# A change to a kernel

A Trainium2 kernel in Tile for eight cores. Each change is traced through the code before it is run; then its result is given, and at the end why.

## The inputs

From the reference program:

~~~python
kernel_name = 'mk_decoder_postln_d1_seqx_r8_f05ee3'
~~~

The reference program's inputs, by name, type and shape, before any split over the cores:

~~~text
x: bfloat16 [8, 128, 256]
ctx_2048: bfloat16 [8, 128, 256]
L0_attn_ln_g: bfloat16 [256]
L0_attn_ln_b: bfloat16 [256]
L0_attn_Wq: bfloat16 [256, 256]
L0_attn_bq: bfloat16 [256]
L0_attn_Wk: bfloat16 [256, 256]
L0_attn_bk: bfloat16 [256]
L0_attn_Wv: bfloat16 [256, 256]
L0_attn_bv: bfloat16 [256]
L0_attn_Wo: bfloat16 [256, 256]
L0_attn_bo: bfloat16 [256]
L0_xattn_ssm_kernel: bfloat16 [16, 256]
L0_xattn_D: bfloat16 [16]
L0_ffn_W_q: bfloat16 [256, 128]
L0_ffn_keys: bfloat16 [2, 64, 64]
L0_ffn_down_embed: bfloat16 [512, 256]
L0_ffn_up_embed: bfloat16 [512, 256]
L0_ffn_gate_w: bfloat16 [256, 1024]
L0_ffn_up_w: bfloat16 [256, 1024]
L0_ffn_down_w: bfloat16 [1024, 256]
~~~

## The kernel

This version passes the check below.

~~~python
import concourse.bass as bass
from concourse import mybir
from concourse.replica_groups import get_dma_mask_from_physical, logical_to_physical_core_id
BF = mybir.dt.bfloat16
F32 = mybir.dt.float32
ALU = mybir.AluOpType
ACT = mybir.ActivationFunctionType
AX = mybir.AxisListType
POOL = mybir.EngineType.Pool
SP = mybir.EngineType.SP
EPS = 1e-5
NEG = -1e30
BIG = 3e38
GROUP = [list(range(8))]
EIGHT = ('hbm', 'core_b', 'core_a')
BITS = tuple({"core_a": 2, "core_b": 1, "hbm": 0}[a] for a in EIGHT)
LN_EXP = "natural_log_exp_and_others"
SILU = "silu_and_others"
def input_shard_spec():
    return {
        "x": (EIGHT, None, None),
        "ctx_2048": (EIGHT, None, None),
        "L0_ffn_keys": (EIGHT[0], None, None),
    }
STORES = ((4,), (1, 3), (5, 6, 7), (2,))
def _bits(mask):
    return bin(mask).count("1")
def _batch(rank):
    return sum(((rank >> k) & 1) << (2 - j) for j, k in enumerate(BITS))
def _rank(batch):
    return sum(((batch >> (2 - j)) & 1) << k for j, k in enumerate(BITS))
def _phys(base, rank):
    return logical_to_physical_core_id(base + rank)
def kernel(tc, ins, outs):
    nc = tc.nc
    out = outs[0]
    ins = {k: v[:] for k, v in ins.items()}
    with (
        tc.sbuf_pool(name="sb", bufs=1) as sb,
        tc.tile_pool(name="dr", bufs=1, space=bass.MemoryType.DRAM) as dr,
        tc.psum_pool(name="ps", bufs=1) as ps,
    ):
        rcv = sb.tile([128, 2, 72], F32, name="rcv")
        gat = [sb.tile([128, len(g), 256], BF, name="gat%d" % k) for k, g in enumerate(STORES)]
        with tc.collective(replica_groups=GROUP, shared_outs=[rcv[:]] + [g[:] for g in gat], sems=1 + len(STORES)) as cc:
            with tc.manual_schedule():
                _body(tc, nc, ins, out, sb, dr, ps, rcv, gat, cc)
def _body(tc, nc, ins, out, sb, dr, ps, rcv, gat, cc):
    V, A, P, T, S = nc.vector, nc.scalar, nc.gpsimd, nc.tensor, nc.sync
    def bank(k, shape=(128, 512), dt=F32, name=None):
        return ps.tile(list(shape), dt, tag="b%d" % k, bufs=1, name=name)
    def mm(o, l, r, start, stop):
        T.matmul(o, lhsT=l, rhs=r, start=start, stop=stop, skip_group_check=True)
    def new(shape, dt, name):
        return sb.tile(list(shape), dt, name=name)
    def row(ap):
        return ap.rearrange("(o d) -> o d", o=1)
    A.preload_act_table_set(LN_EXP)
    x = new([128, 256], BF, "x")
    S.dma_start(out=x[:], in_=ins["x"][0])
    ctx = new([128, 256], BF, "ctx")
    S.dma_start(out=ctx[:], in_=ins["ctx_2048"][0])
    kpad = new([16, 384], BF, "kpad")
    V.memset(kpad[:], 0.0)
    S.dma_start(out=kpad[:, 128:384], in_=ins["L0_xattn_ssm_kernel"])
    brow = new([128, 2, 256], BF, "brow")
    V.memset(brow[:], 0.0)
    cols = new([128, 3, 2], BF, "cols")
    def column(eng, k, key):
        with nc.allow_non_contiguous_dma(reason="tiny vectors"):
            eng.dma_start(out=cols[:, k], in_=ins["L0_attn_" + key].rearrange("(c p) -> p c", p=128))
    def weight(name, n, key):
        t = new([128, 2, n], BF, name)
        S.dma_start(out=t[:], in_=ins[key].rearrange("(c p) n -> p c n", p=128))
        return t
    def rows(name, n, key):
        t = new([128, n, 256], BF, name)
        S.dma_start(out=t[:], in_=ins[key].rearrange("(c p) n -> p c n", p=128))
        return t
    column(S, 0, "ln_g")
    column(S, 1, "ln_b")
    wq = weight("wq", 256, "L0_attn_Wq")
    wk = weight("wk", 256, "L0_attn_Wk")
    S.dma_start(out=brow[0:1, 1], in_=row(ins["L0_attn_bk"]))
    wv = weight("wv", 256, "L0_attn_Wv")
    vec = new([1, 256], BF, "vec")
    S.dma_start(out=vec[:], in_=row(ins["L0_attn_bv"]))
    wo = new([128, 2, 256], BF, "wo")
    for c in range(2):
        S.dma_start(out=wo[:, c], in_=ins["L0_attn_Wo"].rearrange("(b i r) n -> i b r n", i=2, r=64)[c])
    column(S, 2, "bo")
    wr = weight("wr", 128, "L0_ffn_W_q")
    de = rows("de", 4, "L0_ffn_down_embed")
    kdram = dr.tile([16, 384], BF, name="kdram")
    toep = [new([128, 8, 256], BF, "toep%d" % g) for g in range(2)]
    kd = kdram[:]
    def toeplitz(g):
        S.dma_start(
            out=toep[g][:],
            in_=bass.AP(tensor=kd.tensor, offset=kd.offset + 1 + g * 8 * 384, ap=[[1, 128], [384, 8], [1, 256]]),
        )
    ident = new([128, 128], BF, "ident")
    V.memset(ident[:], 1.0)
    cmq = new([128, 128], BF, "cmq")
    V.memset(cmq[:], 0.0)
    warm = new([128, 512], BF, "warm")
    V.memset(warm[:], 0.0)
    cmk = new([128, 128], BF, "cmk")
    V.memset(cmk[:], BIG)
    ones = new([128, 128], BF, "ones")
    V.memset(ones[:], 1.0)
    eps_t = new([128, 1], F32, "eps_t")
    V.memset(eps_t[:], EPS)
    P.affine_select(out=ident[:], in_=ident[:], pattern=[[-1, 128]], compare_op=ALU.is_equal, fill=0.0, base=0, channel_multiplier=1)
    P.affine_select(out=cmq[:], in_=cmq[:], pattern=[[-1, 128]], compare_op=ALU.is_ge, fill=NEG, base=0, channel_multiplier=1)
    dvec = new([16, 1], BF, "dvec")
    P.dma_start(out=dvec[:], in_=ins["L0_xattn_D"].rearrange("(p o) -> p o", o=1))
    P.dma_start(out=brow[0:1, 0], in_=row(ins["L0_attn_bq"]))
    perm = new([128, 128], BF, "perm")
    P.tensor_copy(perm.rearrange("p (i h) -> p i h", h=16), ident.rearrange("p (h i) -> p i h", i=8))
    P.affine_select(out=cmk[:], in_=cmk[:], pattern=[[1, 128]], compare_op=ALU.is_ge, fill=0.0, base=0, channel_multiplier=-1)
    P.tensor_tensor(kpad[:, 128:129], kpad[:, 128:129], dvec[:], ALU.add)
    P.dma_start(out=kdram[:], in_=kpad[:])
    def ln_scale(st, n):
        mv = new([128, 2], F32, "mv" + n)
        V.bn_aggr(out=mv[:], in_=st)
        lg = new([128, 1], F32, "lg" + n)
        A.activation(out=lg[:], in_=mv[:, 1:2], func=ACT.Ln, bias=eps_t[:], scale=1.0)
        rs = new([128, 1], F32, "rs" + n)
        A.activation(out=rs[:], in_=lg[:], func=ACT.Exp, scale=-0.5)
        return mv, rs
    def sub_mean(dst, src, mv):
        V.tensor_scalar(out=dst, in0=src, scalar1=mv[:, 0:1], scalar2=None, op0=ALU.subtract)
    def times(eng, dst, src, s):
        eng.tensor_scalar(out=dst, in0=src, scalar1=s, scalar2=None, op0=ALU.mult)
    def causal_bias(t):
        mm(t[:], ident[:], cmq[:].rearrange("p (o k) -> p o k", o=1).broadcast_to([128, 4, 128]), True, False)
    def keep_warm(t, n):
        mm(t, warm[:, 0:128], warm[:, 0:n], False, False)
    warm_ps = bank(5, name="warm_ps")
    for k in range(2):
        mm(warm_ps[:], warm[:, 0:128], warm[:], True, True)
    st0 = new([128, 6], F32, "st0")
    V.bn_stats(out=st0[:], in_=x[:])
    mv0, rs0 = ln_scale(st0[:], "0")
    xc = new([128, 256], BF, "xc")
    sub_mean(xc[:], x[:], mv0)
    ctxr = new([128, 2, 128], BF, "ctxr")
    cx = ctx[:]
    V.tensor_copy(ctxr[:], bass.AP(tensor=cx.tensor, offset=cx.offset + 127, ap=[list(cx.ap[0]), [128, 2], [-1, 128]]))
    dg0 = new([128, 128], BF, "dg0")
    times(V, dg0[:], ident[:], rs0[:])
    s_t = [bank(i, name="s%d" % i) for i in range(4)]
    for i in range(4):
        causal_bias(s_t[i])
    xt_ps = [bank(k, (128, 128), name="xt_ps%d" % k) for k in (4, 6)]
    for c in range(2):
        mm(xt_ps[c][:], xc[:, c * 128:(c + 1) * 128], dg0[:], True, True)
    kc_ps = bank(7, (128, 2, 128), name="kc_ps")
    for m in range(2):
        mm(kc_ps[:, m], ctxr[:, m], perm[:], m == 0, m == 1)
    keep_warm(s_t[3][:, 0:256], 256)
    sel4 = new([128, 4], F32, "sel4")
    V.tensor_reduce(out=sel4[:], in_=ident.rearrange("p (i r) -> p r i", i=4)[:, 0:4, :], axis=AX.X, op=ALU.max)
    colf = new([128, 2, 2], F32, "colf")
    V.tensor_copy(colf[:], cols[:, 0:2])
    xt = new([128, 2, 128], BF, "xt")
    V.tensor_scalar(out=xt[:, 0], in0=xt_ps[0][:], scalar1=colf[:, 0, 0:1], scalar2=colf[:, 1, 0:1], op0=ALU.mult, op1=ALU.add)
    A.activation(out=xt[:, 1], in_=xt_ps[1][:], func=ACT.Identity, scale=colf[:, 0, 1:2], bias=colf[:, 1, 1:2])
    pm = new([128, 2], F32, "pm")
    V.tensor_reduce(out=pm[:], in_=ident.rearrange("p (i a d) -> p a i d", i=4, a=2), axis=AX.XY, op=ALU.max)
    vaug = new([128, 16, 17], BF, "vaug")
    V.memset(vaug[:], 1.0)
    nmx = new([128, 4, 32], BF, "nmx")
    V.memset(nmx[:], 0.0)
    kct = new([128, 2, 8, 16], BF, "kct")
    A.copy(kct[:], kc_ps.rearrange("p m (i h) -> p m i h", h=16))
    toeplitz(0)
    toeplitz(1)
    q_ps = [bank(k, (128, 128), name="q_ps%d" % k) for k in (5, 6)]
    k_ps = [bank(k, (128, 128), name="k_ps%d" % k) for k in (4, 7)]
    for j, (w, t) in enumerate(((wq, q_ps), (wk, k_ps))):
        for b in range(2):
            f = slice(b * 128, (b + 1) * 128)
            for c in range(2):
                mm(t[b][:], w[:, c, f], xt[:, c], c == 0, False)
            mm(t[b][:], brow[:, j, f], ones[:], False, True)
    qm = new([128, 2, 2, 128], BF, "qm")
    kt = new([128, 2, 128], BF, "kt")
    keep_warm(s_t[0][:], 512)
    for par in range(2):
        A.activation(out=qm[:, par, 0], in_=q_ps[0][:], func=ACT.Copy, scale=pm[:, par:par + 1])
        times(V, qm[:, par, 1], q_ps[1][:], pm[:, par:par + 1])
    A.copy(kt[:, 0], k_ps[0][:])
    V.tensor_copy(kt[:, 1], k_ps[1][:])
    rmat = new([128, 128], BF, "rmat")
    V.memset(rmat[:], 0.0)
    nj = new([128, 128], BF, "nj")
    V.memset(nj[:], -1.0 / 256)
    keyz = new([128, 2, 64], BF, "keyz")
    V.memset(keyz[:], 0.0)
    cen = new([128, 128], BF, "cen")
    V.tensor_scalar(out=cen[:], in0=ident[:], scalar1=-1.0 / 256, scalar2=None, op0=ALU.add)
    for hf in range(2):
        S.dma_start(out=keyz[hf * 64:(hf + 1) * 64, hf], in_=ins["L0_ffn_keys"][0])
    wu = weight("wu", 1024, "L0_ffn_up_w")
    wg = weight("wg", 1024, "L0_ffn_gate_w")
    wd = rows("wd", 8, "L0_ffn_down_w")
    ue = rows("ue", 4, "L0_ffn_up_embed")
    pick = new([128, 4, 128], BF, "pick")
    A.copy(pick[:], sel4[:].rearrange("p (j o) -> p j o", o=1).broadcast_to([128, 4, 128]))
    def rg(i):
        return slice(32 * i, 32 * i + 32)
    for b in range(2):
        for par in range(2):
            for i in range(4):
                j = 2 * b + par
                mm(s_t[i][:, j * 128:(j + 1) * 128], qm[rg(i), par, b], kt[rg(i), b], False, j == 3)
    v_ps = bank(5, (128, 256), name="v_ps")
    for c in range(2):
        mm(v_ps[:], xt[:, c], wv[:, c], c == 0, False)
    mm(v_ps[:], ones[0:1], vec[:], False, True)
    mean_wo = new([128, 2], F32, "mean_wo")
    scrap = new([128, 256], BF, "scrap")
    def row_mean(c):
        A.activation(out=scrap[:], in_=wo[:, c], func=ACT.Copy, scale=1.0 / 256, accum_out=mean_wo[:, c:c + 1])
    row_mean(0)
    A.copy(vaug[:, :, 0:16], v_ps.rearrange("p (h d) -> p h d", d=16))
    row_mean(1)
    st_t = {i: bank(4 + i, name="st%d" % i) for i in range(4)}
    def scores_t(order):
        for b in range(2):
            for i in order:
                mm(st_t[i][:, b * 256:(b + 1) * 256], kt[rg(i), b], qm[rg(i), :, b], b == 0, False)
    scores_t((0, 2, 3))
    scores_t((1,))
    pt = new([128, 4, 4, 128], BF, "pt")
    nmt = new([128, 128], BF, "nmt")
    def row_max(i):
        V.tensor_reduce(out=nmx[:, i, 0:4], in_=s_t[i].rearrange("p (j k) -> p j k", j=4), axis=AX.X, op=ALU.max, negate=True)
    nm_ps = {}
    def max_t(i):
        nm_ps[i] = bank(i, (128, 128), name="nm%d" % i)
        mm(nm_ps[i][rg(i)], nmx[:, i], ident[:], True, True)
    def max_evac(eng, i):
        eng(nmt[rg(i)], nm_ps[i][rg(i)])
    def sub_max(i):
        for j in range(4):
            mm(st_t[i][:, j * 128:(j + 1) * 128], pick[rg(i), j], nmt[rg(i)], False, j == 3)
    def expo(i):
        A.activation(out=pt[:, i].rearrange("p j q -> p (j q)"), in_=st_t[i][:], func=ACT.Exp, scale=0.25)
    def causal(i):
        V.tensor_tensor(pt[:, i], pt[:, i], cmk[:].rearrange("p (o q) -> p o q", o=1).broadcast_to([128, 4, 128]), ALU.min)
    av_ps, avn = {}, {}
    avt = new([128, 2, 128], BF, "avt")
    at_ps = {}
    def values(i):
        c = i // 2
        if i % 2 == 0:
            av_ps[c] = bank(1 + c, (128, 2, 2, 2, 17), name="av%d" % c)
        for j in range(4):
            mm(av_ps[c][:, j // 2, i % 2, j % 2], pt[:, i, j], vaug[:, 8 * (j // 2) + 2 * i + j % 2], True, True)
    rz = {}
    def inverse(c):
        rz[c] = new([128, 8], F32, "rz%d" % c)
        V.reciprocal(rz[c][:], av_ps[c].rearrange("p b i a e -> p (b i a) e")[:, :, 16])
    def average(c):
        avv = av_ps[c].rearrange("p b i a e -> p (b i a) e")
        avn[c] = new([128, 8, 16], BF, "avn%d" % c)
        V.tensor_tensor(avn[c][:], avv[:, :, 0:16], rz[c][:].rearrange("p (h o) -> p h o", o=1).broadcast_to([128, 8, 16]), ALU.mult)
    def turn(c):
        at_ps[c] = bank((3, 1)[c], (128, 128), BF, name="at%d" % c)
        T.transpose(at_ps[c][:], avn[c].rearrange("p h d -> p (h d)"), ident[:])
    kv = new([128, 2, 8, 8, 16], BF, "kv")
    cv = new([128, 2, 8, 2, 8, 8], BF, "cv")
    cv_ps = {}
    for m in range(2):
        P.tensor_tensor(
            kv[:, m],
            kct[:, m].rearrange("p i (o h) -> p i o h", o=1).broadcast_to([128, 8, 8, 16]),
            kct[:, m].rearrange("p (o j) h -> p o j h", o=1).broadcast_to([128, 8, 8, 16]),
            ALU.mult,
        )
    woc = new([128, 2, 256], BF, "woc")
    P.tensor_tensor(woc[:], wo[:], mean_wo[:].rearrange("p (c o) -> p c o", o=1).broadcast_to([128, 2, 256]), ALU.subtract)
    perm2 = new([128, 128], BF, "perm2")
    for d in range(2):
        P.tensor_copy(perm2.rearrange("p (d i h) -> p d h i", d=2, i=8)[:, d], ident.rearrange("p (d h i) -> p d h i", d=2, i=8)[:, d])
    permt = new([128, 128], BF, "permt")
    for d in range(2):
        P.tensor_copy(permt.rearrange("p (d h i) -> p d i h", d=2, i=8)[:, d], ident.rearrange("p (d i h) -> p d i h", d=2, i=8)[:, d])
    halves = new([128, 128], BF, "halves")
    for f in range(2):
        P.tensor_copy(halves.rearrange("p (h i f) -> p f i h", f=2, i=8)[:, f], ident.rearrange("p (f i h) -> p f i h", f=2, i=8)[:, f])
    def conv(hg, ks=range(4)):
        if 0 in ks:
            cv_ps[hg] = bank(4 + hg, (128, 4, 2, 64), name="cv%d" % hg)
        tp = toep[hg // 2]
        for k in ks:
            h = 4 * hg + k
            mm(cv_ps[hg][:, k], tp[:, h % 8, 0:128], kv[:, :, :, :, h].rearrange("p m i j -> p m (i j)"), k == 0, False)
            mm(cv_ps[hg][:, k, 1], tp[:, h % 8, 128:256], kv[:, 0, :, :, h].rearrange("p i j -> p (i j)"), False, k == 3)
    def conv_evac(eng, hg):
        eng(
            cv.rearrange("p m i d j h -> p (m i) d j h")[:, :, hg // 2, :, 4 * (hg % 2):4 * (hg % 2) + 4],
            cv_ps[hg].rearrange("p h m (i j) -> p (m i) j h", i=8),
        )
    for i in range(4):
        row_max(i)
    max_t(0)
    max_evac(A.copy, 0)
    keep_warm(st_t[3][:, 0:256], 256)
    max_t(1)
    max_evac(A.copy, 1)
    sub_max(0)
    expo(0)
    sub_max(1)
    max_t(2)
    max_evac(A.copy, 2)
    expo(1)
    max_t(3)
    max_evac(V.tensor_copy, 3)
    sub_max(2)
    expo(2)
    x1_ps = bank(0, (128, 256), name="x1_ps")
    def attended(part):
        if part == 0:
            mm(x1_ps[:], ident[:], xc[:], True, False)
        elif part == 1:
            for c in range(2):
                for m in range(2):
                    mm(x1_ps[:, m * 128:m * 128 + 128], cols[:, 2, c:c + 1].broadcast_to([128, 128]), cen[:] if c == m else nj[:], False, False)
        else:
            mm(x1_ps[:], avt[:, part - 2], woc[:, part - 2], False, part == 3)
    sub_max(3)
    expo(3)
    attended(0)
    causal(0)
    causal(1)
    conv(0)
    values(0)
    conv(1)
    values(1)
    causal(2)
    causal(3)
    inverse(0)
    conv_evac(A.copy, 0)
    values(2)
    average(0)
    attended(1)
    values(3)
    conv_evac(A.copy, 1)
    conv(2)
    inverse(1)
    turn(0)
    average(1)
    V.tensor_copy(avt[:, 0], at_ps[0][:])
    conv(3, (0, 1))
    conv_evac(A.copy, 2)
    turn(1)
    V.tensor_copy(avt[:, 1], at_ps[1][:])
    conv(3, (2, 3))
    conv_evac(V.tensor_copy, 3)
    attended(2)
    attended(3)
    junk = new([128, 256], BF, "junk")
    ss1 = new([128, 1], F32, "ss1")
    lg1 = new([128, 1], F32, "lg1")
    rs1 = new([128, 1], F32, "rs1")
    A.activation(out=junk[:], in_=x1_ps[:], func=ACT.Square, accum_out=ss1[:])
    A.activation(out=lg1[:], in_=ss1[:], func=ACT.Ln, scale=1.0 / 256, bias=eps_t[:])
    A.activation(out=rs1[:], in_=lg1[:], func=ACT.Exp, scale=-0.5)
    x1c = new([128, 256], BF, "x1c")
    V.tensor_copy(x1c[:], x1_ps[:])
    perms = new([128, 128], BF, "perms")
    times(V, perms[:], perm[:], rs1[:])
    perms2 = new([128, 128], BF, "perms2")
    A.activation(out=perms2[:], in_=perm2[:], func=ACT.Copy, scale=rs1[:])
    wrt_ps = bank(4, (128, 2, 128), name="wrt_ps")
    wrt = new([128, 2, 128], BF, "wrt")
    wqk = new([128, 2, 2, 64], BF, "wqk")
    for c in range(2):
        for k in range(2):
            mm(wrt_ps[:, c], wr[:, k], cen[:] if k == c else nj[:], c == 0 and k == 0, c == 1 and k == 1)
    det = new([128, 2, 4, 128], BF, "det")
    det_ps = {}
    def turn_down(c):
        det_ps[c] = bank(5 + c, (128, 4, 128), BF, name="det_ps%d" % c)
        for b in range(4):
            T.transpose(det_ps[c][:, b], de[:, b, c * 128:(c + 1) * 128], ident[:])
    qt_ps = [bank(k, (128, 128), name="qt_ps%d" % k) for k in (1, 2)]
    for m in range(2):
        mm(qt_ps[m][:], x1c[:, m * 128:(m + 1) * 128], perms[:], True, True)
    qx = new([128, 2, 8, 16], BF, "qx")
    V.tensor_copy(qx[:, 0].rearrange("p i h -> p (i h)"), qt_ps[0][:])
    A.copy(qx[:, 1].rearrange("p i h -> p (i h)"), qt_ps[1][:])
    turn_down(0)
    x2_ps = [bank(k, (128, 128), name="x2_ps%d" % k) for k in (0, 3)]
    for m in range(2):
        mm(x2_ps[m][:], perms2[:], x1c[:, m * 128:(m + 1) * 128], True, False)
    pr = new([128, 2, 8, 2, 8, 8], BF, "pr")
    def product(eng, m, i0, i1):
        eng.tensor_tensor(
            pr[:, m, i0:i1].rearrange("p i d j h -> p (i d) j h"),
            cv[:, m, i0:i1].rearrange("p i d j h -> p (i d) j h"),
            qx[:, m, i0:i1].rearrange("p i (d o h) -> p (i d) o h", d=2, o=1).broadcast_to([128, 2 * (i1 - i0), 8, 8]),
            ALU.mult,
        )
    def collect(m, i0, i1):
        last = (7, 4)[m]
        for i in range(i0, i1):
            mm(x2_ps[m][:], pr[:, m, i].rearrange("p d j h -> p (d j h)"), ident[:], False, i == last)
    A.copy(wrt[:], wrt_ps[:])
    A.copy(det[:, 0], det_ps[0][:])
    wqk_ps = bank(7, (128, 2, 128), name="wqk_ps")
    turn_down(1)
    product(P, 1, 5, 8)
    product(V, 0, 0, 4)
    collect(0, 0, 4)
    product(V, 0, 4, 8)
    for c in range(2):
        mm(wqk_ps[:, c], wrt[:, c], keyz.rearrange("p h k -> p (h k)"), c == 0, c == 1)
    A.copy(wqk.rearrange("p c h k -> p c (h k)"), wqk_ps[:])
    collect(0, 4, 8)
    product(V, 1, 0, 5)
    x2u = new([128, 256], BF, "x2u")
    A.copy(x2u[:, 0:128], x2_ps[0][:])
    collect(1, 5, 8)
    collect(1, 0, 5)
    A.copy(x2u[:, 128:256], x2_ps[1][:])
    A.copy(det[:, 1], det_ps[1][:])
    idle_ps = bank(5, name="idle_ps")
    def idle(n):
        for k in range(n):
            mm(idle_ps[:], warm[:, 0:128], warm[:], True, True)
    st2 = new([128, 2, 6], F32, "st2")
    for m in range(2):
        V.bn_stats(out=st2[:, m], in_=x2_ps[m][:])
    tu_ps = [bank(1 + c, (128, 128), BF, name="tu_ps%d" % c) for c in range(2)]
    for c in range(2):
        T.transpose(tu_ps[c][:], x2u[:, c * 128:(c + 1) * 128], ident[:])
    tu = new([128, 2, 128], BF, "tu")
    V.tensor_copy(tu[:, 0], tu_ps[0][:])
    A.copy(tu[:, 1], tu_ps[1][:])
    r_ps = bank(6, (128, 2, 64), name="r_ps")
    for c in range(2):
        mm(r_ps.rearrange("p f k -> p (f k)"), tu[:, c], wqk[:, c].rearrange("p f k -> p (f k)"), c == 0, c == 1)
    mv2, rs2 = ln_scale(st2[:], "2")
    permts = new([128, 128], BF, "permts")
    A.activation(out=permts[:], in_=permt[:], func=ACT.Copy, scale=rs2[:])
    top = new([128, 2, 8], F32, "top")
    x2c = new([128, 256], BF, "x2c")
    sub_mean(x2c[:], x2u[:], mv2)
    raw = new([128, 2, 72], F32, "raw")
    snd = new([128, 2, 72], F32, "snd")
    for d in range(2):
        V.max(out=top[:, d], in_=r_ps[:, d])
    for f in range(2):
        V.tensor_scalar(out=raw[:, f, 8:72], in0=r_ps[:, f], scalar1=top[:, f, 0:1], scalar2=None, op0=ALU.subtract)
    P.tensor_tensor(raw[:, :, 0:8], top[:], top[:, :, 0:1].broadcast_to([128, 2, 8]), ALU.subtract)
    A.activation(out=snd[:], in_=raw[:], func=ACT.Exp, scale=rs2[:])
    A.preload_act_table_set(SILU)
    t2_ps = [bank(k, (128, 128), name="t2_ps%d" % k) for k in (0, 3)]
    for c in range(2):
        mm(t2_ps[c][:], x2c[:, c * 128:(c + 1) * 128], permts[:], True, True)
    o_ps = bank(2, (128, 256), name="o_ps")
    mm(o_ps[:], permts[:], x2c[:], True, False)
    t2 = new([128, 2, 128], BF, "t2")
    for c in range(2):
        V.tensor_copy(t2[:, c], t2_ps[c][:])
    for arm in tc.SwitchCoreId([POOL], n=128):
        c = arm.logical % 8
        base = arm.logical - c
        b = _batch(c)
        n = 16 if b < 4 else 72
        for d in sorted(range(2), key=lambda d: (_rank(2 * (b % 4) + d) ^ c) & 4, reverse=True):
            ph = _phys(base, _rank(2 * (b % 4) + d))
            for hf in range(2):
                cc.remote_dma(
                    rcv[64 * hf:64 * hf + 64, b // 4, 0:n], snd[64 * d:64 * d + 64, hf, 0:n], remote_sem=cc.sems[0], pid=ph % 8,
                    routing_id=arm.pa.rid, dma_engine_mask=get_dma_mask_from_physical(int(arm), ph),
                )
        tot = 2 * sum(_bits(get_dma_mask_from_physical(_phys(base, s), int(arm))) for s in (_rank(b // 2), _rank(4 + b // 2)))
        cc.wait_inc(cc.sems[0], tot, acquire=[rcv[:]])
    def blocks(t, w, b2, halves_first=False):
        order = [(b, c) for b in range(4) for c in range(2)]
        if halves_first:
            order.sort(key=lambda bc: bc[1])
        for k, (b, c) in enumerate(order):
            blk = 4 * b2 + b
            mm(t[:, b * 128:(b + 1) * 128], w[:, c, blk * 128:(blk + 1) * 128], t2[:, c], k == 0, k == 7)
    sg = new([128, 2, 512], BF, "sg")
    hh = new([128, 8, 128], BF, "hh")
    sz = new([128, 4, 128], BF, "sz")
    g_ps = [bank(k, name="g_ps%d" % k) for k in (6, 7)]
    u_ps = [bank(4 + b2, name="u_ps%d" % b2) for b2 in range(2)]
    for b2 in range(2):
        blocks(g_ps[b2], wg, b2, b2 == 0)
        A.activation(out=sg[:, b2], in_=g_ps[b2][:], func=ACT.Silu)
    for b2 in range(2):
        blocks(u_ps[b2], wu, b2)
    z_ps = bank(3, name="z_ps")
    for b in range(4):
        for c in range(2):
            mm(z_ps[:, b * 128:(b + 1) * 128], det[:, c, b], t2[:, c], b == 0 and c == 0, b == 3 and c == 1)
    ex, ext, ey, eyt = rcv[:, 0, 8:16], rcv[:, 0, 0:8], rcv[:, 1, 8:72], rcv[:, 1, 0:8]
    def outer(eng, dst, a, b, na, nb):
        eng.tensor_tensor(
            dst,
            a.rearrange("p (a o) -> p a o", o=1).broadcast_to([128, na, nb]),
            b.rearrange("p (o b) -> p o b", o=1).broadcast_to([128, na, nb]),
            ALU.mult,
        )
    p64 = new([128, 8, 8], F32, "p64")
    p512 = [new([128, 4, 64], F32, "p512%d" % k) for k in range(2)]
    t8 = new([128, 8], F32, "t8")
    gw = new([128, 2, 256], BF, "gw")
    acc = new([128, 2], F32, "acc")
    zs = new([128, 1], F32, "zs")
    rzs = new([128, 1], F32, "rzs")
    dz = new([128, 128], BF, "dz")
    gt_ps = [bank(k, (128, 2, 128), name="gt_ps%d" % k) for k in range(2)]
    we = new([128, 4, 128], BF, "we")
    def hidden(b0, b1):
        k, f = b0 // 4, slice(b0 % 4 * 128, (b1 - 1) % 4 * 128 + 128)
        V.tensor_tensor(hh[:, b0:b1].rearrange("p b t -> p (b t)"), u_ps[k][:, f], sg[:, k, f], ALU.mult)
    def gate(k):
        pf = p512[k].rearrange("p a b -> p (a b)")
        V.scalar_tensor_tensor(out=gw[:, k], in0=pf, scalar=t8[:, 7:8], in1=pf, op0=ALU.is_ge, op1=ALU.mult, accum_out=acc[:, k:k + 1])
    def turn_gate(k):
        for b in range(2):
            mm(gt_ps[k][:, b], gw[:, k, b * 128:b * 128 + 128], dz[:], b == 0, (k, b) == (0, 1))
    def dense(bs):
        for b in bs:
            mm(o_ps[:], hh[:, b], wd[:, b], False, False)
    def weigh(k):
        V.tensor_tensor(we[:, 2 * k:2 * k + 2], gt_ps[k][:], sz[:, 2 * k:2 * k + 2], ALU.mult)
    def sparse(k):
        for b in range(2 * k, 2 * k + 2):
            mm(o_ps[:], we[:, b], ue[:, b], False, b == 3)
    outer(V, p64[:], ext, eyt, 8, 8)
    for k in range(2):
        outer(P, p512[k][:], ex[:, 4 * k:4 * k + 4], ey, 4, 64)
    V.max(out=t8[:], in_=p64.rearrange("p a b -> p (a b)"))
    V.tensor_reduce(out=zs[:], in_=t8[:], axis=AX.X, op=ALU.add)
    gate(0)
    V.reciprocal(rzs[:], zs[:])
    A.activation(out=dz[:], in_=halves[:], func=ACT.Copy, scale=rzs[:])
    ub = new([128, 256], BF, "ub")
    A.copy(ub[:], u_ps[1][:, 256:512])
    P.tensor_tensor(hh[:, 6:8].rearrange("p b t -> p (b t)"), ub[:], sg[:, 1, 256:512], ALU.mult)
    A.activation(out=sz.rearrange("p b t -> p (b t)"), in_=z_ps[:], func=ACT.Silu)
    A.preload_act_table_set(LN_EXP)
    hidden(0, 4)
    gate(1)
    hidden(4, 6)
    V.scalar_tensor_tensor(out=rmat[:, 127:128], in0=zs[:], scalar=acc[:, 0:1], in1=acc[:, 1:2], op0=ALU.subtract, op1=ALU.subtract)
    turn_gate(0)
    dense(range(4))
    turn_gate(1)
    mm(gt_ps[1][:, 1], rmat[:], dz[:], False, True)
    dense(range(4, 8))
    weigh(0)
    sparse(0)
    weigh(1)
    sparse(1)
    st3 = new([128, 6], F32, "st3")
    V.bn_stats(out=st3[:], in_=o_ps[:])
    mv3, rs3 = ln_scale(st3[:], "3")
    oc = new([128, 256], F32, "oc")
    sub_mean(oc[:], o_ps[:], mv3)
    o = new([128, 256], BF, "o")
    times(V, o[:], oc[:], rs3[:])
    for arm in tc.SwitchCoreId([POOL, SP], n=128):
        c = arm.logical % 8
        base = arm.logical - c
        b = _batch(c)
        if c != 0:
            ph = _phys(base, 0)
            k = [b in g for g in STORES].index(True)
            cc.remote_dma(
                gat[k][:, STORES[k].index(b)], o[:], remote_sem=cc.sems[1 + k], pid=ph % 8,
                routing_id=arm.pa.rid, dma_engine_mask=get_dma_mask_from_physical(int(arm), ph),
            )
        else:
            nc.sync.dma_start(out=out[0], in_=o[:])
            for k, g in enumerate(STORES):
                tot = sum(_bits(get_dma_mask_from_physical(_phys(base, _rank(s)), int(arm))) for s in g)
                cc.wait_inc(cc.sems[1 + k], tot, acquire=[gat[k][:]])
                step = g[1] - g[0] if len(g) > 1 else 1
                dst = out[g[0]:g[0] + step * len(g)].rearrange("(b k) p d -> k p b d", k=step)[0]
                nc.sync.dma_start(out=dst, in_=gat[k][:])
~~~

## The check

Each version is built for the chip and then run in the instruction-level simulator with its race detector on. The run must end, and the outputs must be finite and agree with the reference within bounds. A version can fail by a data race, a semaphore race, a deadlock, NaN or inf, wrong values, a read of memory that it has not written, or a refusal by the build. The simulator fills memory that was never written with NaN and refuses most reads of bytes that still belong to an earlier tile. Tile gives a tile its slot at its first write; tiles of one tag take their slots in the order in which the code first writes them, while other ready work may be reordered; a deadlock over slots is found when the kernel is built.

## Change 1, to the kernel above

~~~diff
--- before.py
+++ after.py
@@ -61,6 +61,10 @@
     ctx = new([128, 256], BF, "ctx")
     S.dma_start(out=ctx[:], in_=ins["ctx_2048"][0])
     kpad = new([16, 384], BF, "kpad")
+    warm = new([128, 512], BF, "warm")
+    ident = new([128, 128], BF, "ident")
+    V.memset(ident[:], 1.0)
+    V.memset(warm[:], 0.0)
     V.memset(kpad[:], 0.0)
     S.dma_start(out=kpad[:, 128:384], in_=ins["L0_xattn_ssm_kernel"])
     brow = new([128, 2, 256], BF, "brow")
@@ -82,9 +86,9 @@
     wq = weight("wq", 256, "L0_attn_Wq")
     wk = weight("wk", 256, "L0_attn_Wk")
     S.dma_start(out=brow[0:1, 1], in_=row(ins["L0_attn_bk"]))
-    wv = weight("wv", 256, "L0_attn_Wv")
     vec = new([1, 256], BF, "vec")
     S.dma_start(out=vec[:], in_=row(ins["L0_attn_bv"]))
+    wv = weight("wv", 256, "L0_attn_Wv")
     wo = new([128, 2, 256], BF, "wo")
     for c in range(2):
         S.dma_start(out=wo[:, c], in_=ins["L0_attn_Wo"].rearrange("(b i r) n -> i b r n", i=2, r=64)[c])
@@ -99,12 +103,8 @@
             out=toep[g][:],
             in_=bass.AP(tensor=kd.tensor, offset=kd.offset + 1 + g * 8 * 384, ap=[[1, 128], [384, 8], [1, 256]]),
         )
-    ident = new([128, 128], BF, "ident")
-    V.memset(ident[:], 1.0)
     cmq = new([128, 128], BF, "cmq")
     V.memset(cmq[:], 0.0)
-    warm = new([128, 512], BF, "warm")
-    V.memset(warm[:], 0.0)
     cmk = new([128, 128], BF, "cmk")
     V.memset(cmk[:], BIG)
     ones = new([128, 128], BF, "ones")
@@ -224,16 +224,14 @@
     scrap = new([128, 256], BF, "scrap")
     def row_mean(c):
         A.activation(out=scrap[:], in_=wo[:, c], func=ACT.Copy, scale=1.0 / 256, accum_out=mean_wo[:, c:c + 1])
+    A.copy(vaug[:, :, 0:16], v_ps.rearrange("p (h d) -> p h d", d=16))
     row_mean(0)
-    A.copy(vaug[:, :, 0:16], v_ps.rearrange("p (h d) -> p h d", d=16))
-    row_mean(1)
     st_t = {i: bank(4 + i, name="st%d" % i) for i in range(4)}
     def scores_t(order):
         for b in range(2):
             for i in order:
                 mm(st_t[i][:, b * 256:(b + 1) * 256], kt[rg(i), b], qm[rg(i), :, b], b == 0, False)
     scores_t((0, 2, 3))
-    scores_t((1,))
     pt = new([128, 4, 4, 128], BF, "pt")
     nmt = new([128, 128], BF, "nmt")
     def row_max(i):
@@ -282,13 +280,16 @@
             ALU.mult,
         )
     woc = new([128, 2, 256], BF, "woc")
-    P.tensor_tensor(woc[:], wo[:], mean_wo[:].rearrange("p (c o) -> p c o", o=1).broadcast_to([128, 2, 256]), ALU.subtract)
+    def center_wo(c):
+        P.tensor_tensor(woc[:, c], wo[:, c], mean_wo[:, c:c + 1].broadcast_to([128, 256]), ALU.subtract)
+    center_wo(0)
     perm2 = new([128, 128], BF, "perm2")
     for d in range(2):
         P.tensor_copy(perm2.rearrange("p (d i h) -> p d h i", d=2, i=8)[:, d], ident.rearrange("p (d h i) -> p d h i", d=2, i=8)[:, d])
     permt = new([128, 128], BF, "permt")
     for d in range(2):
         P.tensor_copy(permt.rearrange("p (d h i) -> p d i h", d=2, i=8)[:, d], ident.rearrange("p (d i h) -> p d i h", d=2, i=8)[:, d])
+    center_wo(1)
     halves = new([128, 128], BF, "halves")
     for f in range(2):
         P.tensor_copy(halves.rearrange("p (h i f) -> p f i h", f=2, i=8)[:, f], ident.rearrange("p (f i h) -> p f i h", f=2, i=8)[:, f])
@@ -307,9 +308,10 @@
         )
     for i in range(4):
         row_max(i)
+    keep_warm(st_t[3][:, 0:256], 256)
     max_t(0)
     max_evac(A.copy, 0)
-    keep_warm(st_t[3][:, 0:256], 256)
+    scores_t((1,))
     max_t(1)
     max_evac(A.copy, 1)
     sub_max(0)
@@ -321,6 +323,7 @@
     max_t(3)
     max_evac(V.tensor_copy, 3)
     sub_max(2)
+    keep_warm(st_t[3][:, 0:256], 256)
     expo(2)
     x1_ps = bank(0, (128, 256), name="x1_ps")
     def attended(part):
@@ -334,6 +337,7 @@
             mm(x1_ps[:], avt[:, part - 2], woc[:, part - 2], False, part == 3)
     sub_max(3)
     expo(3)
+    row_mean(1)
     attended(0)
     causal(0)
     causal(1)
~~~

### Trace

1. Hunks in order.
 - `warm` and `ident` allocation and memsets move ahead of `V.memset(kpad[:], 0.0)`.
 - The `vec` load moves ahead of the `wv` load on the SP queue.
 - The old `ident`/`warm` lines go.
 - The `vaug` copy now precedes `row_mean(0)`. `row_mean(1)` and `scores_t((1,))` leave their places.
 - The single `P.tensor_tensor(woc...)` becomes `center_wo(0)`, issued at once, and `center_wo(1)`, issued after `permt`.
 - `keep_warm(st_t[3]...)` moves ahead of `max_t(0)`, and `scores_t((1,))` lands after `max_evac(A.copy, 0)`.
 - A second `keep_warm(st_t[3]...)` follows `sub_max(2)`.
 - `row_mean(1)` is now called after `expo(3)`.

2. Memset moves. Does any reader of `ident` or `warm` come before its writer? `P.affine_select(out=ident[:]...)` and the first `mm(warm_ps[:], warm[:, 0:128], warm[:], True, True)` are both later in the text. The names are bound once each, with unchanged shapes. Closed.

3. `vec` before `wv`. They are separate tiles with separate DMAs, and the readers are the `v_ps` matmuls far below. Tile puts a wait on each. Nothing found.

4. ACT order around `v_ps`. `vaug` is first set by `V.memset(vaug[:], 1.0)`, then columns 0:16 are overwritten from `v_ps`. That copy needs only `v_ps` and the memset; `row_mean(0)` needs only `wo`. `scrap` is written by ACT alone and read by nobody. The exchange is harmless.

5. `scores_t((1,))` on bank 5. Tag b5 is first written in the order `warm_ps`, `q_ps[0]`, `v_ps`, `st1`, `cv1`. `st1` now gets its first write after `max_evac(A.copy, 0)`. The last reader of `v_ps` is the `vaug` copy, much earlier on ACT, so the slot can be released. The first reuse, `conv(1)`, stays after `expo(1)`. For i=1, the writes are b=0 with start True on columns 0:256, then b=1 with start False on 256:512, whose bits the start cleared, so they overwrite. `sub_max(1)` comes later and accumulates. Does `max_t(1)` disturb it? That writes bank 1. No deadlock and no lost sum.

6. `keep_warm` on `st_t[3]`, bank 7. Both calls add `warm` (zeros) with start False to columns 0:256, whose bits were set by `scores_t((0, 2, 3))`. The second call falls before `sub_max(3)` closes the group and before `expo(3)` reads it. Values are unchanged; TensorE matmuls complete in program order, as the Trainium skill's TensorE page states.

7. `center_wo` operands. c=0: out `woc[:, 0]` [128,256] BF, in `wo[:, 0]` [128,256], and `mean_wo[:, 0:1]` broadcast to [128,256]. All are in SBUF, which GpSimd can reach. Shapes agree, and c=1 has the same form.

8. Who writes `mean_wo` before each read? `mean_wo = new([128, 2], F32, "mean_wo")` has no memset. Its only writer is `accum_out=mean_wo[:, c:c + 1]` in `row_mean`.
 - c=0: `row_mean(0)` is called right after the `vaug` copy, and `center_wo(0)` is traced after it. Written, then read.
 - c=1: `center_wo(1)` is traced after the `permt` copies and before `halves`. `row_mean(1)` is traced only after `expo(3)`, past the `row_max` loop and all the `max_t`/`sub_max` calls.
 
 Dependencies follow the order in which the code traces accesses, so the Pool instruction has no producer for column 1 to wait on. The relation recorded is the reverse: the later ACT write waits for the Pool read. In the former text both `row_mean` calls stood ahead of the single subtract.

9. Could the order come out right by timing? The write-after-read edge holds `row_mean(1)` behind `center_wo(1)`, so on every schedule column 1 is read while never written. The tile has its slot from column 0, so the read lands in bytes of `mean_wo` that hold the NaN fill. The pair is ordered, hence no data race. `center_wo(1)` waits for nothing from `row_mean(1)`, hence no cycle either.

10. Consequence downstream. `woc[:, 1]` would be NaN in all 256 columns, `attended(3)` multiplies it into `x1_ps`, and every later value would carry it. The first event is still the read itself.

11. `row_mean(1)` at its new place. It lies after `expo(3)` on ACT, writes `scrap` and a column nobody reads afterwards; harmless but useless.

12. Weighing. Steps 2 to 7 close. Step 8 is certain on every schedule: `center_wo(1)` reads `mean_wo[:, 1:2]` ahead of its only writer. The forecast is a failure by a read of never-written memory, with NaN spreading as the second way the same fault could be reported.

Verdict before the run: it reads memory that it has not written, or goes out of bounds (chance of passing: 3 in 100).

### Result

The version read memory that it had not written, or went out of bounds.

~~~text
concourse.bass_interp.WorkerFailure: Worker process crashed during simulation: 1 (exit code 1), 2 (exit code 1), 3 (exit code 1), 4 (exit code 1), 5 (exit code 1), 6 (exit code 1), 7 (exit code 1), 8 (exit code 1)
Worker 1 raised RuntimeError: Attempt to read data for sbuf tensor mean_wo_284 (id: 58) accessed memory that's uninitialized
(The other workers' errors are in this exception's `raised`, and on stderr.)
~~~

## Trying a fix

Step 8 found this fault. The message's `mean_wo_284` is the tile `mean_wo`, whose column 1 `center_wo(1)` reads ahead of `row_mean(1)`. A repair must trace the read after that write; moving `center_wo(1)` there keeps the deferred `row_mean(1)` and the split subtract.

~~~diff
--- before.py
+++ after.py
@@ -290,5 +290,4 @@
     for d in range(2):
         P.tensor_copy(permt.rearrange("p (d h i) -> p d i h", d=2, i=8)[:, d], ident.rearrange("p (d i h) -> p d i h", d=2, i=8)[:, d])
-    center_wo(1)
     halves = new([128, 128], BF, "halves")
     for f in range(2):
@@ -339,4 +338,5 @@
     expo(3)
     row_mean(1)
+    center_wo(1)
     attended(0)
     causal(0)
~~~

Column 1 of `mean_wo` is now written by ACT before Pool reads it, and Tile makes the subtract wait for that write. `woc[:, 1]` is still written before `attended(3)`, its only reader. Pool meets the subtract after the `halves` copies and before `product(P, 1, 5, 8)`; ACT's `row_mean(1)` reads only `wo`, and neither it nor the work ahead of it on ACT waits for Pool's work from the subtract on, so no cycle arises. No tile or space is added. The remaining risk is a second fault in the moved `scores_t((1,))` or the extra `keep_warm`, which looks small. Chance of passing: 93 in 100.

The patched version passed the check.

The run confirms that with `center_wo(1)` traced after `row_mean(1)` nothing unwritten is read and no second fault shows; the patched version was not run on a chip. The patch cures the fault. It gives up only the early Pool place of `center_wo(1)`, ahead of `halves`; the deferred `row_mean(1)` and the split stay. Tracing `row_mean(1)` before the early `center_wo(1)` would be another mend, giving up that deferral.

## Why change 1 failed

A dependency follows the order in which the code traces accesses: a read waits for writes traced before it, and a write traced later waits for the read. Before the change both `row_mean` calls stood ahead of the single subtract, so both columns had a writer to wait for.

A chip would be harmed as well (not run): the code itself subtracts stale SBUF bytes in place of the row mean, and `woc[:, 1]` feeds `x1_ps` through `attended(3)`.

The trace in hindsight. The forecast made before the change was run was right. Steps 8 and 9 decided it, and they hold. The result settles the doubt left in step 12, whether NaN would be reported first: the uninitialized read was.

Step 5 is incomplete. It lists the first writes of tag b5 as "`warm_ps`, `q_ps[0]`, `v_ps`, `st1`, `cv1`" and stops there. The code goes on to `det_ps[0]`, `idle_ps` (never written, as `idle` is not called) and `u_ps[1]`. The order up to `cv1` is right and the conclusion stands; the patched version, which keeps the moved `scores_t((1,))`, passed. Step 10 goes too far in saying that every later value would carry the NaN: `wrt`, `wqk` and `det` are computed later from weights and constants alone, though the output itself would carry it.

To carry over. When a multi-column statistic is split into per-column producer and consumer calls that are moved separately, check for each column that the producing call stands before the consuming one in the text; Tile gives a read no wait on a write traced later.
